# A change to a kernel

A Trainium2 kernel in raw Bass. Each change is traced through the code before it is run; then its result is given, and at the end why.

## The inputs

From the reference program:

~~~python
kernel_name = 'mk_xattn_ffn_d2_seqx_r8_c4bdf8'
~~~

The reference program's inputs, by name, type and shape:

~~~text
x: float32 [16, 64, 512]
ctx_4096: float32 [16, 64, 512]
mask_BxSxS2_ff0: float32 [16, 64, 64]
L0_xattn_wq: float32 [512, 4096]
L0_xattn_wk: float32 [512, 1024]
L0_xattn_wv: float32 [512, 1024]
L0_xattn_wo: float32 [4096, 512]
L0_ffn_w_gate: float32 [1376, 512]
L0_ffn_w_up: float32 [1376, 512]
L0_ffn_w_down: float32 [512, 1376]
L1_xattn_Wq: float32 [512, 4096]
L1_xattn_Wk: float32 [512, 1024]
L1_xattn_Wv: float32 [512, 1024]
L1_xattn_Wo: float32 [4096, 512]
L1_xattn_q_norm_w: float32 [128]
L1_xattn_k_norm_w: float32 [128]
L1_ffn_gamma: float32 [512]
L1_ffn_beta: float32 [512]
L1_ffn_w1: float32 [512, 512]
L1_ffn_b1: float32 [512]
L1_ffn_w3: float32 [512, 512]
L1_ffn_b3: float32 [512]
~~~

## The kernel

This version passes the check below. Parts that the changes do not touch are left out, as marked.

~~~python
from contextlib import ExitStack
import concourse.bass as bass
from concourse import mybir
F32 = mybir.dt.float32
F32R = mybir.dt.float32r
BF16 = mybir.dt.bfloat16
I32 = mybir.dt.int32
ACT = mybir.ActivationFunctionType
ALU = mybir.AluOpType
AX = mybir.AxisListType
P = 128
NB, S, DM = 16, 64, 512
TOK = NB * S
NT = TOK // P
KT = DM // P
HD = 128
NQ, NKV = 32, 8
GROUP = NQ // NKV
BANK = 512
HALF = TOK // BANK
# ... lines 21 to 25 left out
ROUND = 1.5 * 2.0 ** 23
QMAX = 127.0
class Count:
    def __init__(self, sem, per=0, credit=0):
        self.sem, self.per, self.credit = sem, per, credit
    def start(self, eng):
        eng.sem_inc(self.sem, self.credit)
    def need(self, eng, it, n):
        assert n + self.credit > 0
        eng.wait_ge(self.sem, it * self.per + (self.credit + n))
class Chain:
    def __init__(self, eng, sem, per=0):
        self.eng, self.sem, self.per, self.n = eng, sem, per, 0
    def step(self, ins, it=0):
# ... lines 40 to 44 left out
def split_product(eng, out, terms, first=True, last=True):
    n = 0
    for lhs_hi, lhs_lo, rhs_hi, rhs_lo in terms:
        for a, b in ((lhs_hi, rhs_hi), (lhs_lo, rhs_hi), (lhs_hi, rhs_lo)):
            ins = eng.matmul(out, a, b, start=(first and n == 0), stop=(last and n == 3 * len(terms) - 1))
# ... lines 50 to 62 left out
def need(eng, sem, n):
    if n > 0:
        eng.wait_ge(sem, n)
# ... lines 66 to 112 left out
def load_inputs(nc, st, x, q_norm, k_norm, rope_cos, rope_sin, rope_cos_rows, rope_sin_rows):
    with ExitStack() as ctx:
# ... lines 115 to 125 left out
        def _(eng):
# ... lines 127 to 129 left out
            eng.affine_select(out=st.ident[:], in_=st.ident[:], compare_op=ALU.not_equal, fill=1.0,
                              base=0, pattern=[[-1, P]], channel_multiplier=1).then_inc(consts, 1)
# ... lines 132 to 149 left out
def rsqrt(chain, eng, v, y, t, it=0):
    chain.step(eng.tensor_scalar(y.bitcast(I32), v.bitcast(I32), -0.5, RSQRT_SEED, ALU.mult, ALU.add), it)
    for n in range(3):
        chain.step(eng.tensor_tensor(t, y, y, ALU.mult), it)
        chain.step(eng.scalar_tensor_tensor(t, t, -0.5, v, ALU.mult, ALU.mult), it)
        last = eng.scalar_tensor_tensor(y, t, 1.5, y, ALU.add, ALU.mult)
# ... lines 156 to 158 left out
def norm_columns(nc, st, tag, weights, together=False, ctx_t=None):
    with ExitStack() as ctx:
        def sb(name, shape, dt=F32):
            return ctx.enter_context(nc.sbuf_tensor(f"{tag}_{name}", shape, dt))
# ... lines 163 to 167 left out
        xn_done, turned, rounded, drained = (st.sem(f"{tag}_{n}") for n in ("xn", "turned", "rounded", "drained"))
        if ctx_t is not None:
            stage = sb("stage", [P, KT, TOK])
            ctx_landed = [st.sem(f"{tag}_ctx_landed{k}") for k in range(KT)]
# ... lines 172 to 200 left out
        def _(eng):
            chain = Chain(eng, chained)
            def lower(t):
                eng.wait_ge(rounded, t + 1)
                eng.tensor_tensor(dest(st.kv_lo, t), src(t), raw(dest(st.kv_hi, t)), ALU.subtract).then_inc(drained, 1)
            for t in range(NT):
                ins = eng.bn_aggr(agg[:, t], st.stats[:, t])
# ... lines 208 to 210 left out
            def normalise(t):
                if t >= 2:
                    eng.wait_ge(turned, t - 1)
                eng.tensor_scalar(xn[:, t % 2], st.x[:, t], agg[:, t, 0:1], rstd[:, t:t + 1],
                                  ALU.subtract, ALU.mult).then_inc(xn_done, 1)
# ... lines 216 to 224 left out
        def _(eng):
            def round_columns(t):
                eng.wait_ge(turned, t + 1)
                eng.activation(dest(st.kv_hi, t), src(t), ACT.Copy).then_inc(rounded, 1)
            def round_ctx(k):
                eng.wait_ge(ctx_landed[k], 16)
                eng.activation(ctx_dest(st.kv_hi, k), ctx_src(k), ACT.Copy).then_inc(ctx_rounded, 1)
# ... lines 232 to 238 left out
        def _(eng):
            for t in range(NT):
                eng.wait_ge(xn_done, t + 1)
                if t >= 4:
                    eng.wait_ge(drained, t - 3)
                for k in range(KT):
                    last = eng.transpose(cols[t % 4][:, k * P:(k + 1) * P], xn[:, t % 2, k * P:(k + 1) * P],
# ... lines 246 to 260 stand in the diff
        def on_keys(name, shape, dt=F32):
            return scope.enter_context(nc.sbuf_tensor(f"{tag}_{name}", shape, dt, side="right"))
        self.y = on_keys("y", [P, NT, DM])
        self.w_raw = on_keys("w_raw", [P, 2, KT, DM])
        self.w_t, self.x_t = on_keys("w_t", [P, 2, KT, DM], BF16), on_keys("x_t", [P, self.RING, KT, P], BF16)
        self.diag, self.w_row = on_keys("diag", [P, 2, KT, P]), on_keys("w_row", [P, 2, DM])
        self.rows = {name: on_keys(name, [P, DM]) for name in self.row_sources}
        self.w_top, self.w_scale, self.w_inv = (sb(n, [P, 2, KT]) for n in ("w_top", "w_scale", "w_inv"))
        self.agg = sb("agg", [P, NT, 2])
        self.var, self.rstd, self.tmp, self.shift = (sb(n, [P, NT]) for n in ("var", "rstd", "tmp", "shift"))
# ... lines 271 to 305 stand in the diff
        for o in range(KT):
            eng.tensor_scalar(self.w_raw[:, l, o], self.w_raw[:, l, o], self.w_inv[:, l, o:o + 1], ROUND, ALU.mult, ALU.add)\
               .then_inc(self.w_lined, 1)
# ... lines 309 to 320 stand in the diff
        for o in range(KT):
            last = eng.matmul(self.proj[job % 4][:, o * P:(o + 1) * P], self.st.ones[:], self.diag[:, l, o],
                              start=True, stop=True)
# ... lines 324 to 342 stand in the diff
                                     ALU.mult, ALU.add))
        chain.step(rsqrt(chain, eng, self.var[:, some], self.rstd[:, some], self.tmp[:, some]))
# ... lines 345 to 351 stand in the diff
        if t == 0:
            eng.wait_ge(self.rows_landed, 64)
        eng.wait_ge(self.normed, t + 1)
        eng.tensor_tensor(self.y[:, t], self.y[:, t], self.rows["gamma"][:], ALU.mult).then_inc(self.weighted, 1)
    def base(self, eng, t):
        eng.wait_ge(self.normed, t + 1)
        eng.tensor_tensor(self.st.x[:, t], self.st.x[:, t], self.rows["b3"][:], ALU.add).then_inc(self.based, 1)
    def find_scale(self, eng, chain, n):
        l, t = self.ITEMS[n]
        if l == 0:
            eng.wait_ge(self.weighted, t + 1)
            if t == 0:
                eng.wait_ge(self.rows_landed, 64)
            chain.step(eng.tensor_tensor(self.y[:, t], self.y[:, t], self.rows["beta"][:], ALU.add))
        else:
            eng.wait_ge(self.gelued, t + 1)
        one = slice(n, n + 1)
        chain.step(eng.tensor_reduce(self.top[:, one], self.y[:, t], AX.X, ALU.max, apply_absolute_value=True))
        chain.step(eng.tensor_scalar(self.scale[:, one], self.top[:, one], 1.0 / QMAX, 1e-8, ALU.mult, ALU.max))
        eng.reciprocal(self.inv[:, one], self.scale[:, one]).then_inc(self.inverted, 1)
    def round(self, eng, n):
        l, t = self.ITEMS[n]
        eng.wait_ge(self.inverted, n + 1)
# ... lines 375 to 396 stand in the diff
                              start=(k == 0), stop=(k == KT - 1))
        last.then_inc(self.proj_full, 1)
    def dequant(self, eng, n):
# ... lines 400 to 411 stand in the diff
        eng.wait_ge(self.biased, t + 1)
# ... lines 413 to 421 stand in the diff
    TKH = NBH * KL // BANK
    SJ = TJ = TKH
    UNITS = 4 * NKV
    w_hi, w_lo, w_split = weights.hi, weights.lo, weights.split
    def filling(g, n):
# ... lines 427 to 439 left out
    proj_job, turn_job, att_job, turned_by = {}, {}, {}, {}
    def number(*what):
        proj_job[what] = len(proj_job)
        if what[0] in ("kv", "q"):
            turn_job[what] = len(turn_job)
# ... lines 445 to 454 left out
    for u in range(UNITS):
        g, n = divmod(u, 4)
        for i, what in enumerate(filling(g, n)):
            number(*what)
            if i == 0 and not rope and u + 1 < UNITS:
                number("sum", u + 1)
        if u + 2 < UNITS:
            number("q", u + 2, 0), number("q", u + 2, 1)
        for i in range(TJ):
# ... lines 464 to 487 stand in the diff
    with ExitStack() as ctx:
        def sb(name, shape, dt=F32):
            return ctx.enter_context(nc.sbuf_tensor(f"{tag}_{name}", shape, dt))
        def sem(name):
            return st.sem(f"{tag}_{name}")
# ... lines 493 to 508 left out
        proj = [ctx.enter_context(nc.psum_tensor(f"{tag}_proj{i}", [P, BANK], F32)) for i in range(4)]
        sco = [ctx.enter_context(nc.psum_tensor(f"{tag}_sco{i}", [P, BANK], F32)) for i in range(2)]
        att = [ctx.enter_context(nc.psum_tensor(f"{tag}_att{i}", [P, BANK], F32)) for i in range(2)]
        proj_full, proj_drained = sem("proj_full"), sem("proj_drained")
# ... lines 513 to 516 left out
        inverted, normed, v_copied = sem("inverted"), sem("normed"), sem("v_copied")
# ... lines 518 to 533 left out
        def key_bank(g, h, i):
            return sco[(SJ * key_unit(g, h) + i) % 2]
        def att_bank(*what):
            return att[att_job[what] % 2]
        def att_room(*what):
            before = att_job[what] - 2
            kind = att_kind[before] if before >= 0 else None
# ... lines 541 to 555 stand in the diff
        def _(eng):
            if rope:
                for g in range(2):
                    eng.dma_start(mask_sb[64 * g:64 * g + 64], mask.rearrange("b q k -> q b k")).then_inc(mask_landed, 16)
            for n in range(RAW_SLOTS, len(weights.turns)):
# ... lines 561 to 563 left out
            if tail:
                eng.wait_ge(proj_full, proj_job["q", UNITS - 1, 1] + 1)
# ... lines 566 to 568 left out
        def _(eng):
            def kv_job(g, h, j):
# ... lines 571 to 580 left out
                last.then_inc(proj_full, 1)
            def q_job(u, a):
# ... lines 583 to 586 left out
                split_product(eng, proj[job % 4][:], [
                    (heads(w_hi[:, chunk])[:, k], heads(w_lo[:, chunk])[:, k], x_cols(st.kv_hi, k, h), x_cols(st.kv_lo, k, h))
                    for k in range(KT)]).then_inc(proj_full, 1)
            def q_sums(u):
# ... lines 591 to 600 left out
                last.then_inc(proj_full, 1)
            def turn_keys(g, h):
                need(eng, sco_drained, SJ * key_unit(g, h))
# ... lines 604 to 612 left out
            def scores(u):
                g, h = u // 4, u % 4 // 2
                if rope:
                    eng.wait_ge(rotated, turn_job["q", u, 1] + 1)
                else:
                    eng.wait_ge(proj_drained, proj_job["q", u, 1] + 1)
                eng.wait_ge(keys_copied, TKH * (2 * g + h + 1))
                for i in range(SJ):
                    job = u * SJ + i
                    need(eng, sco_drained, job - 1)
                    for c in range(NBH // SJ):
                        b = NBH // SJ * i + c
                        key, cols = slice((NBH * h + b) * KL, (NBH * h + b + 1) * KL), slice(c * KL, (c + 1) * KL)
                        if rope:
                            for a in range(2):
                                last = eng.matmul(sco[job % 2][S * a:S * a + S, cols], q_cols[:, u % 4, b, a, :],
                                                  k_cols[:, key], start=True, stop=True)
                        else:
                            last = eng.matmul(sco[job % 2][:, cols], q_cols[:, u % 4, b, :, :], k_cols[:, key],
                                              start=True, stop=True)
                    last.then_inc(sco_full, 1)
            def turn(u):
                flat = probs[:, u % 2].rearrange("p b k -> p (b k)")
                eng.wait_ge(normed, u + 1)
                for i in range(TJ):
                    turned, out = att_room("turn", u, i)
                    need(eng, turned_copied, turned)
                    need(eng, out_drained, out)
                    if i:
                        eng.wait_ge(normed_late, u + 1)
                    bank = att_bank("turn", u, i)
                    for c in range(4):
                        last = eng.transpose(bank[:, c * P:(c + 1) * P], flat[:, (4 * i + c) * P:(4 * i + c + 1) * P],
                                             st.ident[:])
                    last.then_inc(att_full, 1)
            def weigh(u):
                g, h = u // 4, u % 4 // 2
                room = [att_room("out", u, i) for i in range(2)]
                eng.wait_ge(v_copied, KVH * (2 * g + h + 1))
                if rope:
                    eng.wait_ge(turned_copied, max(turned_by["turn", u, 0] + 1, room[0][0], room[1][0]))
                    need(eng, out_drained, max(room[0][1], room[1][1]))
# ... lines 655 to 663 left out
                for i in range(2):
                    eng.wait_ge(turned_copied, max(turned_by["turn", u, i] + 1, room[i][0]))
                    need(eng, out_drained, room[i][1])
# ... lines 667 to 671 left out
            def project(g, h, t, p):
                job = proj_job["out", g, h, t]
                eng.wait_ge(w_split, weights.ready(g, C_O + 2 * p + 1))
                eng.wait_ge(out_drained, 2 * (4 * g + 2 * h + p + 1))
                if p == 0:
                    room(eng, job)
                last = split_product(eng, proj[job % 4][:], [
                    (o_hi[:, a, 2 * t:2 * t + 2, :], o_lo[:, a, 2 * t:2 * t + 2, :], w_hi[:, C_O + a], w_lo[:, C_O + a])
                    for a in (2 * p, 2 * p + 1)], first=(p == 0), last=(p == 1))
                if p == 1:
                    last.then_inc(proj_full, 1)
# ... lines 683 to 689 left out
            def fill_rest(work):
                for i, what in enumerate(work[1:]):
                    if what[0] == "kv":
                        kv_job(*what[1:])
                        continue
                    if i:
                        project(*what[1:], 0)
                    project(*what[1:], 1)
# ... lines 698 to 708 left out
            for u in range(UNITS - 2):
                scores(u)
                work = filling(*divmod(u, 4))
# ... lines 712 to 715 left out
                turn(u)
                q_job(u + 2, 1)
                if keys_after(u):
                    turn_keys(*keys_after(u))
                weigh(u)
            u, g = UNITS - 2, NKV - 1
            scores(u)
# ... lines 723 to 735 stand in the diff
                weigh(u + 1)
# ... lines 737 to 759 stand in the diff
            def rope_k(g, h, j):
                what = "kv", g, h, j
                job, r, half = proj_job[what], turn_job[what], HD // 2
                bank = proj[job % 4][:].rearrange("p (b w d) -> p b w d", b=2, w=2)
                a, b = (t[:, r % 2, 0:2 * HD].rearrange("p (b d) -> p b d", b=2) for t in (turn_a, turn_b))
                eng.wait_ge(v_copied, KVH * (2 * g + h) + j + 1)
                need(eng, rotated, r - 1)
                eng.tensor_tensor(a, bank[:, :, 0], st.rope_cos_rows[:].unsqueeze(1).broadcast_to([P, 2, HD]), ALU.mult)
                for src, dst in ((half, 0), (0, half)):
                    sin = st.rope_sin_rows[:, dst:dst + half].unsqueeze(1).broadcast_to([P, 2, half])
                    last = eng.tensor_tensor(b[:, :, dst:dst + half], bank[:, :, 0, src:src + half], sin, ALU.mult)
                last.then_inc(proj_drained, 1)
            def rope_q(u, i):
# ... lines 773 to 775 left out
                eng.wait_ge(proj_full, job + 1)
                need(eng, rotated, r - 1)
                eng.tensor_tensor(a, bank, st.rope_cos[:].unsqueeze(1).broadcast_to([P, NBH, S]), ALU.mult)
                for src, dst in ((64, 0), (0, 64)):
                    sin = st.rope_sin[src:src + 64].unsqueeze(1).broadcast_to([64, NBH, S])
                    last = eng.tensor_tensor(b[dst:dst + 64], bank[src:src + 64], sin, ALU.mult)
                last.then_inc(proj_drained, 1)
            def take_k(g, h, j):
# ... lines 784 to 786 left out
                eng.tensor_copy(k_rows[:, 2 * j:2 * j + 2], bank[:, :, 0]).then_inc(proj_drained, 1)
                if j % 2 == 1:
                    i = j // 2
                    eng.tensor_reduce(k_sum[:, 4 * i:4 * i + 4], k_squares[:, i], AX.X, ALU.add).then_inc(k_summed, 1)
# ... lines 791 to 794 left out
            def take_q(u, a):
# ... lines 796 to 799 left out
                eng.tensor_copy(q_cols[:, u % 4, :, a, :], proj[job % 4][:].rearrange("p (b s) -> p b s", s=S))\
                   .then_inc(proj_drained, 1)
            def q_means(u):
# ... lines 803 to 805 left out
                eng.wait_ge(proj_full, job + 1)
                eng.tensor_scalar(q_mean[:, u % 2], proj[job % 4][:, 0:NBH], 1.0 / HD, RMS_EPS, ALU.mult, ALU.add)\
                   .then_inc(proj_drained, 1)
            def q_refine(u):
                if rope:
                    return
                eng.wait_ge(proj_drained, proj_job["sum", u] + 1)
                chain.step(rsqrt(chain, eng, q_mean[:, u % 2], q_rms[:, u % 2], q_tmp[:, u % 2]))
            def scale_scores(u):
                h = u % 4 // 2
                if not rope:
                    for i in range(SJ):
                        job, n = u * SJ + i, NBH // SJ
                        eng.wait_ge(sco_full, job + 1)
                        ins = eng.tensor_reduce(top[:, u % 2, n * i:n * (i + 1)],
# ... lines 821 to 827 left out
                eng.scalar_tensor_tensor(probs[:, u % 2], bank, SM_SCALE, mask_sb[:, NBH * h:NBH * (h + 1)],
                                         ALU.mult, ALU.add).then_inc(sco_drained, 1)
# ... lines 830 to 834 left out
            def add_up(u):
                if rope:
                    eng.wait_ge(expd, u + 1)
                    chain.step(eng.tensor_reduce(total[:, u % 2], probs[:, u % 2], AX.X, ALU.add))
                    eng.reciprocal(total[:, u % 2], total[:, u % 2]).then_inc(inverted, 1)
                    return
                eng.wait_ge(sco_drained, SJ * (u + 1))
                eng.reciprocal(total[:, u % 2], total[:, u % 2]).then_inc(inverted, 1)
                eng.wait_ge(inverted, u + 1)
                half = probs[:, u % 2, NBH // 2:]
                eng.tensor_tensor(half, half, total[:, u % 2, NBH // 2:].unsqueeze(2)
                                  .broadcast_to([P, NBH // 2, KL]), ALU.mult).then_inc(normed_late, 1)
            def out_low(u):
                for i in range(2):
                    eng.wait_ge(out_rounded, 2 * u + i + 1)
                    bank = att_bank("out", u, i)[:].rearrange("p (b g s) -> p b g s", g=2, s=S)
                    eng.tensor_tensor(o_slice(o_lo, u, i), bank, raw(o_slice(o_hi, u, i)), ALU.subtract)\
                       .then_inc(out_drained, 1)
            def add_out(g, h, t):
                job, row = proj_job["out", g, h, t], 4 * h + t
# ... lines 855 to 861 stand in the diff
                        eng.bn_stats(st.stats[:, row], st.x[:, row]).then_inc(st.stats_done, 1)
            def take(what):
                if what[0] == "out":
                    add_out(*what[1:])
                elif rope:
# ... lines 867 to 878 left out
            for u in range(UNITS - 2):
                work = filling(*divmod(u, 4))
# ... lines 881 to 886 left out
                if len(work) > 1:
                    take(work[-1])
                q_refine(u + 1)
                take_q(u + 2, 0)
                take_q(u + 2, 1)
                out_low(u)
            u, g = UNITS - 2, NKV - 1
# ... lines 894 to 903 stand in the diff
                out_low(u)
                add_up(u + 1)
                out_low(u + 1)
# ... lines 907 to 939 stand in the diff
                if g == NKV:
                    return
                for chunk in chunks:
                    weights.round_chunk(eng, weights.turn_of[g, chunk])
            def copy_v(g, h, j):
                job, half, pair = proj_job["kv", g, h, j], 2 * g + h, tile_of(h, j)
                bank = proj[job % 4][:].rearrange("p (b w d) -> p b w d", b=2, w=2)
                eng.wait_ge(proj_full, job + 1)
# ... lines 948 to 951 left out
                eng.activation(v_rows[:, pair:pair + 2], bank[:, :, 1], ACT.Copy).then_inc(v_copied, 1)
            def square_q(u, a):
# ... lines 954 to 956 left out
                eng.wait_ge(proj_full, job + 1)
                eng.activation(squares[:, u % 2, :, a, :], proj[job % 4][:].rearrange("p (b s) -> p b s", s=S), ACT.Square)\
                   .then_inc(q_squared, 1)
            def copy_keys(g, h):
                for i in range(TKH):
                    eng.wait_ge(keys_full, TKH * (2 * g + h) + i + 1)
                    part = slice((TKH * h + i) * BANK, (TKH * h + i + 1) * BANK)
                    eng.activation(k_cols[:, part], key_bank(g, h, i)[:], ACT.Copy,
                                   scale=1.0 if rope else st.qk_norm[:, 0:1]).then_inc(keys_copied, 1)
            def exponentials(u):
# ... lines 967 to 971 left out
                for b in range(NBH):
                    i, c = b // (NBH // SJ), b % (NBH // SJ)
                    one = slice(b, b + 1)
                    ins = eng.activation(probs[:, u % 2, b], sco[(u * SJ + i) % 2][:, c * KL:(c + 1) * KL], ACT.Exp,
                                         bias=low[:, u % 2, one], scale=q_rms[:, u % 2, one],
                                         accum_out=total[:, u % 2, one])
                    if c == NBH // SJ - 1:
                        ins.then_inc(sco_drained, 1)
            def copy_turned(u):
                for i in range(TJ):
                    slot = u % 2 if rope else i
                    eng.wait_ge(att_full, att_job["turn", u, i] + 1)
                    eng.activation(probs_t[:, slot], att_bank("turn", u, i)[:], ACT.Copy).then_inc(turned_copied, 1)
            def round_out(u):
                for i in range(2):
                    eng.wait_ge(att_full, att_job["out", u, i] + 1)
                    bank = att_bank("out", u, i)[:].rearrange("p (b g s) -> p b g s", g=2, s=S)
                    if i == 0:
                        g, h = u // 4, u % 4 // 2
                        done = (g, 0) if h == 1 else (g - 1, 1)
                        if done[0] >= 0:
                            eng.wait_ge(proj_full, proj_job["out", *done, 3] + 1)
                    eng.activation(o_slice(o_hi, u, i), bank, ACT.Copy).then_inc(out_rounded, 1)
# ... lines 995 to 1018 left out
            u = UNITS - 2
            exponentials(u)
            copy_turned(u)
            exponentials(u + 1)
            round_out(u)
            if not tail:
# ... lines 1025 to 1061 stand in the diff
                if g == NKV:
                    return
                for chunk in chunks:
                    weights.split_chunk(eng, weights.turn_of[g, chunk])
            def rotate(*what):
                if not rope:
                    return
                r = turn_job[what]
                eng.wait_ge(proj_drained, proj_job[what] + 1)
# ... lines 1071 to 1078 left out
                eng.tensor_tensor(dst, a, b, ALU.add).then_inc(rotated, 1)
# ... lines 1080 to 1087 left out
            def normalise(u):
                eng.wait_ge(inverted, u + 1)
                n = NBH if rope else NBH // 2
                eng.tensor_tensor(probs[:, u % 2, 0:n], probs[:, u % 2, 0:n],
                                  total[:, u % 2, 0:n].unsqueeze(2).broadcast_to([P, n, KL]), ALU.mult)\
                   .then_inc(normed, 1)
# ... lines 1094 to 1099 left out
            for u in range(UNITS - 2):
                g, n = divmod(u, 4)
                work = [what for what in filling(g, n) if what[0] == "kv"]
# ... lines 1103 to 1117 left out
                    split_w(g, C_O, C_O + 1)
                rotate("q", u + 2, 1)
                if n == 0:
                    split_w(g, C_O + 2, C_O + 3)
            normalise(UNITS - 2)
# ... lines 1123 to 1152 stand in the diff
class FfnWeights:
    def __init__(self, nc, st, scope, tag, w_gate_t, w_up_t, w_down_t):
        self.raw = scope.enter_context(nc.sbuf_tensor(f"{tag}_w_raw", [P, 3, KT * P], F32))
        self.gu_hi, self.gu_lo = (scope.enter_context(nc.sbuf_tensor(f"{tag}_gu_{n}", [P, 2, 2, KT, P], F32R))
                                  for n in ("hi", "lo"))
# ... lines 1158 to 1193 left out
def int_ffn(nc, st, tag, weights):
    QBITS = 128.0
    PAIRS = 2 * HALF
    with ExitStack() as ctx:
        def sb(name, shape, dt=F32):
            return ctx.enter_context(nc.sbuf_tensor(f"{tag}_{name}", shape, dt))
# ... lines 1200 to 1203 left out
        banks = [ctx.enter_context(nc.psum_tensor(f"{tag}_bank{i}", [P, BANK], F32)) for i in range(8)]
# ... lines 1205 to 1208 left out
        pair_drained = count("pair_drained", HALF, PAIRS)
# ... lines 1210 to 1246 left out
        def _(eng):
            def body(c, sub, m, m_next):
# ... lines 1249 to 1252 left out
                for h in range(HALF):
                    pair_full.need(eng, c, h + 1)
                    pair_drained.need(eng, c, h + 1 - HALF)
# ... lines 1256 to 1286 left out
        def _(eng):
# ... lines 1288 to 1290 left out
            def body(c, sub, m, m_next):
                chain.n = 0
                def multiply(h):
                    gated.need(eng, c, h + 1)
                    clipped.need(eng, c, h + 1 - HALF)
                    eng.tensor_tensor(val[:m, h], banks[4 * sub + 2 * h + 1][:m], act[:m, h], ALU.mult)\
                       .then_inc(pair_drained.sem, 1)
# ... lines 1298 to 1346 left out
def build(nc, a, out):
    st = State()
    with ExitStack() as ctx:
        st.sem = lambda name: ctx.enter_context(nc.semaphore(name))
        def sb(name, shape, dt=F32):
            return ctx.enter_context(nc.sbuf_tensor(name, shape, dt))
        st.x = sb("x_rows", [P, NT, DM])
        st.ident, st.ones = sb("ident", [P, P]), sb("ones", [P, P])
        st.qk_norm = sb("qk_norm", [P, 1])
        st.stats = sb("stats", [P, NT, 6])
        st.stats_done = st.sem("stats_done")
# ... lines 1358 to 1362 left out
        with columns_scope("kv0", 2 * TOK) as scope:
            st.rope_cos, st.rope_sin = (scope.enter_context(nc.sbuf_tensor(n, [P, S], F32)) for n in ("rope_cos", "rope_sin"))
            st.rope_cos_rows, st.rope_sin_rows = (
                scope.enter_context(nc.sbuf_tensor(n, [P, HD], F32)) for n in ("rope_cos_rows", "rope_sin_rows"))
# ... lines 1367 to 1395 left out
    for name, given, turn in LAYOUT:
# ... lines 1397 to 1412 left out
~~~

## The check

Each version is built for the chip and then run in the instruction-level simulator with its race detector on. The run must end, and the outputs must be finite and agree with the reference within bounds. A version can fail by a data race, a semaphore race, a deadlock, NaN or inf, wrong values, a read of memory that it has not written, or a refusal by the build. The simulator fills memory that was never written with NaN and refuses most reads of bytes that still belong to an earlier tile.

## Change 1, to the kernel above

~~~diff
--- before.py
+++ after.py
@@ -246,15 +246,18 @@
                                          st.ident[:])
                 last.then_inc(turned, 1)
 class QuantFfn:
-    ITEMS = [(l, HALF * 2 * h + t) for h in range(HALF) for l in range(2) for t in range(HALF * 2)]
+    ITEMS = [(l, t) for l in range(2) for t in range(NT)]
+    FLIPS = [("w", 0, k) for k in range(KT)] + [("x", n) for n in range(7)] + [("w", 1, k) for k in range(KT)] + [
+        ("x", n) for n in range(7, 16)]
     RING = 4
+    LATE = (13, 15)
     def __init__(self, nc, st, scope, tag, gamma, beta, w1, b1, w3, b3, out):
         def sb(name, shape, dt=F32):
             return scope.enter_context(nc.sbuf_tensor(f"{tag}_{name}", shape, dt))
         def sem(name):
             return st.sem(f"{tag}_{name}")
         self.st = st
-        self.at = {item: n for n, item in enumerate(self.ITEMS)}
+        self.flip_of = {what: n for n, what in enumerate(self.FLIPS)}
         self.weights = [w.rearrange("(o p) i -> p o i", p=P) for w in (w1, w3)]
         self.row_sources = {"gamma": gamma, "beta": beta, "b1": b1, "b3": b3}
         self.out_rows = out.rearrange("b s d -> (b s) d").rearrange("(t p) d -> p t d", p=P)
@@ -271,35 +274,38 @@
         self.top, self.scale, self.inv = (sb(n, [P, len(self.ITEMS)]) for n in ("top", "scale", "inv"))
         self.rows_landed, self.out_landed = sem("rows_landed"), sem("out_landed")
         self.w_landed = [sem(f"w_landed{l}") for l in range(2)]
-        self.w_inverted, self.w_lined, self.w_copied = (sem(f"w_{n}") for n in ("inverted", "lined", "copied"))
-        self.diag_done, self.w_rowed = sem("diag_done"), sem("w_rowed")
+        self.w_inverted, self.w_lined = sem("w_inverted"), sem("w_lined")
+        self.diag_done = sem("diag_done")
         self.stats_taken, self.scaled, self.normed = sem("stats_taken"), sem("scaled"), sem("normed")
         self.weighted, self.inverted, self.lined = sem("weighted"), sem("inverted"), sem("lined")
-        self.x_turned, self.x_copied = sem("x_turned"), sem("x_copied")
-        self.biased, self.gelued, self.based, self.summed = sem("biased"), sem("gelued"), sem("based"), sem("summed")
-    def share(self, banks, job_of, room, proj_full, proj_drained, drained):
+        self.flipped, self.copied = sem("flipped"), sem("copied")
+        self.biased, self.gelued, self.based = sem("biased"), sem("gelued"), sem("based")
+        self.summed = [sem("summed"), sem("summed_late")]
+    def share(self, banks, job_of, room, proj_full, proj_drained):
         self.proj, self.turned = banks
-        self.job_of, self.room, self.proj_full, self.proj_drained, self.drained = job_of, room, proj_full, proj_drained, drained
+        self.job_of, self.room, self.proj_full, self.proj_drained = job_of, room, proj_full, proj_drained
     def load(self, eng):
         eng.dma_start(self.w_raw[:, 0], self.weights[0]).then_inc(self.w_landed[0], 16)
         for name, row in self.rows.items():
             eng.dma_start(row[:], self.row_sources[name].partition_broadcast(P)).then_inc(self.rows_landed, 16)
         eng.dma_start(self.w_raw[:, 1], self.weights[1]).then_inc(self.w_landed[1], 16)
     def store(self, eng):
-        stored = 0
-        for l, t in self.ITEMS:
-            if l == 1:
-                stored += 1
-                eng.wait_ge(self.summed, stored)
-                eng.dma_start(self.out_rows[:, t], self.st.x[:, t]).then_inc(self.out_landed, 16)
+        stored = [0, 0]
+        for n in range(NT, 2 * NT):
+            t, late = self.ITEMS[n][1], int(n in self.LATE)
+            stored[late] += 1
+            eng.wait_ge(self.summed[late], stored[late])
+            eng.dma_start(self.out_rows[:, t], self.st.x[:, t]).then_inc(self.out_landed, 16)
         eng.wait_ge(self.out_landed, 16 * NT)
     def scale_weights(self, eng, chain, l):
         eng.wait_ge(self.w_landed[l], 16)
         chain.step(eng.tensor_reduce(self.w_top[:, l], self.w_raw[:, l], AX.X, ALU.max, apply_absolute_value=True))
         chain.step(eng.tensor_scalar(self.w_scale[:, l], self.w_top[:, l], 1.0 / QMAX, 1e-8, ALU.mult, ALU.max))
         eng.reciprocal(self.w_inv[:, l], self.w_scale[:, l]).then_inc(self.w_inverted, 1)
+    def spread_scales(self, eng, l):
+        eng.wait_ge(self.w_inverted, l + 1)
         for o in range(KT):
-            ins = eng.tensor_scalar(self.diag[:, l, o], self.st.ident[:], self.w_scale[:, l, o:o + 1], None, ALU.mult)
+            ins = eng.activation(self.diag[:, l, o], self.st.ident[:], ACT.Copy, scale=self.w_scale[:, l, o:o + 1])
         ins.then_inc(self.diag_done, 1)
     def round_weights(self, eng, l):
         eng.wait_ge(self.w_inverted, l + 1)
@@ -309,12 +315,13 @@
     def turn_weights(self, eng, l):
         eng.wait_ge(self.w_lined, KT * (l + 1))
         for k in range(KT):
-            job = self.job_of["w", l, k]
-            self.room(eng, job)
+            flip = self.flip_of["w", l, k]
+            need(eng, self.copied, flip - 1)
             for o in range(KT):
-                last = eng.transpose(self.proj[job % 4][:, o * P:(o + 1) * P], self.w_raw[:, l, o, k * P:(k + 1) * P],
+                last = eng.transpose(self.turned[flip % 2][:, o * P:(o + 1) * P], self.w_raw[:, l, o, k * P:(k + 1) * P],
                                      self.st.ident[:])
-            last.then_inc(self.proj_full, 1)
+            last.then_inc(self.flipped, 1)
+    def spread_weight_row(self, eng, l):
         job = self.job_of["row", l]
         eng.wait_ge(self.diag_done, l + 1)
         self.room(eng, job)
@@ -324,19 +331,19 @@
         last.then_inc(self.proj_full, 1)
     def copy_weights(self, eng, l):
         for k in range(KT):
-            job = self.job_of["w", l, k]
-            eng.wait_ge(self.proj_full, job + 1)
-            eng.activation(self.w_t[:, l, k], self.proj[job % 4][:], ACT.Copy, bias=-ROUND).then_inc(self.w_copied, 1)
+            flip = self.flip_of["w", l, k]
+            eng.wait_ge(self.flipped, flip + 1)
+            eng.activation(self.w_t[:, l, k], self.turned[flip % 2][:], ACT.Copy, bias=-ROUND).then_inc(self.copied, 1)
     def copy_weight_row(self, eng, l):
         job = self.job_of["row", l]
         eng.wait_ge(self.proj_full, job + 1)
         eng.tensor_copy(self.w_row[:, l], self.proj[job % 4][:]).then_inc(self.proj_drained, 1)
     def take_stats(self, eng, t):
         eng.bn_stats(self.st.stats[:, t], self.st.x[:, t]).then_inc(self.stats_taken, 1)
-    def scale_rows(self, eng, chain, pair):
-        some = slice(2 * pair, 2 * pair + 2)
-        eng.wait_ge(self.stats_taken, 2 * pair + 2)
-        for t in range(2 * pair, 2 * pair + 2):
+    def scale_rows(self, eng, chain, h):
+        some = slice(4 * h, 4 * h + 4)
+        eng.wait_ge(self.stats_taken, 4 * h + 4)
+        for t in range(4 * h, 4 * h + 4):
             ins = eng.bn_aggr(self.agg[:, t], self.st.stats[:, t])
         chain.step(ins)
         chain.step(eng.tensor_scalar(self.var[:, some], self.agg[:, some, 1], 1.0 + LN_EPS, LN_EPS * LN_EPS,
@@ -345,7 +352,7 @@
         eng.scalar_tensor_tensor(self.shift[:, some], self.agg[:, some, 0], -1.0, self.rstd[:, some], ALU.mult, ALU.mult)\
            .then_inc(self.scaled, 1)
     def normalise(self, eng, t):
-        eng.wait_ge(self.scaled, t // 2 + 1)
+        eng.wait_ge(self.scaled, t // 4 + 1)
         eng.activation(self.y[:, t], self.st.x[:, t], ACT.Identity, bias=self.shift[:, t:t + 1],
                        scale=self.rstd[:, t:t + 1]).then_inc(self.normed, 1)
     def weigh(self, eng, t):
@@ -375,22 +382,24 @@
         eng.activation(self.y[:, t], self.y[:, t], ACT.Copy, scale=self.inv[:, n:n + 1], bias=ROUND).then_inc(self.lined, 1)
     def turn(self, eng, n):
         l, t = self.ITEMS[n]
+        flip = self.flip_of["x", n]
         eng.wait_ge(self.lined, n + 1)
-        need(eng, self.x_copied, n - 1)
+        need(eng, self.copied, flip - 1)
         for k in range(KT):
-            last = eng.transpose(self.turned[n % 2][:, k * P:(k + 1) * P], self.y[:, t, k * P:(k + 1) * P], self.st.ident[:])
-        last.then_inc(self.x_turned, 1)
+            last = eng.transpose(self.turned[flip % 2][:, k * P:(k + 1) * P], self.y[:, t, k * P:(k + 1) * P],
+                                 self.st.ident[:])
+        last.then_inc(self.flipped, 1)
     def copy(self, eng, n):
-        eng.wait_ge(self.x_turned, n + 1)
+        flip = self.flip_of["x", n]
+        eng.wait_ge(self.flipped, flip + 1)
         if n >= self.RING:
             eng.wait_ge(self.proj_full, self.job_of["x", n - self.RING] + 1)
-        eng.activation(self.x_t[:, n % self.RING].rearrange("p k n -> p (k n)"), self.turned[n % 2][:], ACT.Copy, bias=-ROUND)\
-           .then_inc(self.x_copied, 1)
+        eng.activation(self.x_t[:, n % self.RING].rearrange("p k n -> p (k n)"), self.turned[flip % 2][:], ACT.Copy, bias=-ROUND)\
+           .then_inc(self.copied, 1)
     def multiply(self, eng, n):
         l, t = self.ITEMS[n]
         job = self.job_of["x", n]
-        eng.wait_ge(self.w_copied, KT * (l + 1))
-        eng.wait_ge(self.x_copied, n + 1)
+        eng.wait_ge(self.copied, max(self.flip_of["x", n], self.flip_of["w", l, KT - 1]) + 1)
         self.room(eng, job)
         for k in range(KT):
             last = eng.matmul(self.proj[job % 4][:], self.x_t[:, n % self.RING, k], self.w_t[:, l, k],
@@ -400,12 +409,12 @@
         l, t = self.ITEMS[n]
         job = self.job_of["x", n]
         eng.wait_ge(self.proj_full, job + 1)
-        eng.wait_ge(self.proj_drained, self.drained(self.job_of["row", l]))
+        eng.wait_ge(self.proj_drained, self.job_of["row", l] + 1)
         eng.scalar_tensor_tensor(self.y[:, t], self.proj[job % 4][:], self.scale[:, n:n + 1], self.w_row[:, l],
                                  ALU.mult, ALU.mult).then_inc(self.proj_drained, 1)
     def bias(self, eng, n):
         l, t = self.ITEMS[n]
-        eng.wait_ge(self.proj_drained, self.drained(self.job_of["x", n]))
+        eng.wait_ge(self.proj_drained, self.job_of["x", n] + 1)
         eng.tensor_tensor(self.y[:, t], self.y[:, t], self.rows["b1"][:], ALU.add).then_inc(self.biased, 1)
     def gelu(self, eng, n):
         l, t = self.ITEMS[n]
@@ -413,9 +422,10 @@
         eng.activation(self.y[:, t], self.y[:, t], ACT.Gelu).then_inc(self.gelued, 1)
     def finish(self, eng, n):
         l, t = self.ITEMS[n]
-        eng.wait_ge(self.proj_drained, self.drained(self.job_of["x", n]))
+        eng.wait_ge(self.proj_drained, self.job_of["x", n] + 1)
         eng.wait_ge(self.based, t + 1)
-        eng.tensor_tensor(self.st.x[:, t], self.st.x[:, t], self.y[:, t], ALU.add).then_inc(self.summed, 1)
+        eng.tensor_tensor(self.st.x[:, t], self.st.x[:, t], self.y[:, t], ALU.add)\
+           .then_inc(self.summed[int(n in self.LATE)], 1)
 def attention(nc, st, tag, rope, weights, mask=None, tail=None):
     KL = S if rope else 2 * S
     KVH = NBH * KL // (2 * P)
@@ -464,24 +474,16 @@
             number_att("turn", u, i)
         for i in range(2):
             number_att("out", u, i)
+    for t in range(4):
+        if tail and t == 2:
+            number("row", 0)
+        number("out", NKV - 1, 1, t)
     if tail:
-        for k in range(KT):
-            number("w", 0, k)
-        number("row", 0)
-    for t in range(4):
-        number("out", NKV - 1, 1, t)
-        if tail:
-            number("x", t)
-    if tail:
-        for k in range(KT):
-            number("w", 1, k)
-        number("row", 1)
-        for n in range(4, len(tail.ITEMS)):
+        for n in range(len(tail.ITEMS)):
+            if n == 6:
+                number("row", 1)
             number("x", n)
     att_kind = list(att_job)
-    proj_kind = list(proj_job)
-    def drained(job):
-        return sum(what[0] != "w" for what in proj_kind[:job + 1])
     def keys_after(u):
         g, n = divmod(u, 4)
         return (g, 1) if n == 1 else (g + 1, 0) if n == 3 and g + 1 < NKV else None
@@ -541,15 +543,9 @@
             turned = turned_by[kind] + 1 if kind in turned_by else 0
             return turned, (2 * kind[1] + kind[2] + 1 if kind and kind[0] == "out" else 0)
         def room(eng, job):
-            if job < 4:
-                return
-            before = proj_kind[job - 4]
-            if before[0] == "w":
-                eng.wait_ge(tail.w_copied, KT * before[1] + before[2] + 1)
-            else:
-                eng.wait_ge(proj_drained, drained(job - 4))
+            need(eng, proj_drained, job - 3)
         if tail:
-            tail.share((proj, sco), proj_job, room, proj_full, proj_drained, drained)
+            tail.share((proj, sco), proj_job, room, proj_full, proj_drained)
         def tile_of(h, j):
             return KVH * 2 * h + 2 * j
         @block.sync
@@ -723,13 +719,13 @@
             work = filling(g, 2)
             fill_first(work)
             q_sums(u + 1)
-            fill_rest(work[:3])
-            scores(u + 1)
-            turn(u)
-            for p in range(2):
-                project(g, 0, 3, p)
-            weigh(u)
             if not tail:
+                fill_rest(work[:3])
+                scores(u + 1)
+                turn(u)
+                for p in range(2):
+                    project(g, 0, 3, p)
+                weigh(u)
                 for t in range(4):
                     project(g, 1, t, 0)
                 turn(u + 1)
@@ -737,23 +733,40 @@
                 for t in range(4):
                     project(g, 1, t, 1)
                 return
-            tail.turn_weights(eng, 0)
+            fill_rest(work[:2])
+            scores(u + 1)
+            for p in range(2):
+                project(g, 0, 2, p)
+            turn(u)
+            for p in range(2):
+                project(g, 0, 3, p)
+            weigh(u)
+            project(g, 1, 0, 0)
+            project(g, 1, 1, 0)
             turn(u + 1)
             weigh(u + 1)
             eng.wait_ge(sco_drained, SJ * UNITS)
+            tail.turn_weights(eng, 0)
+            tail.spread_weight_row(eng, 0)
+            project(g, 1, 0, 1)
+            project(g, 1, 1, 1)
+            for p in range(2):
+                project(g, 1, 2, p)
             tail.turn(eng, 0)
-            for t in range(4):
-                for p in range(2):
-                    project(g, 1, t, p)
-                if t < 3:
-                    tail.turn(eng, t + 1)
-                tail.multiply(eng, t)
-            tail.turn_weights(eng, 1)
-            tail.turn(eng, 4)
-            for n in range(4, len(tail.ITEMS)):
-                if n + 1 < len(tail.ITEMS):
-                    tail.turn(eng, n + 1)
+            tail.turn(eng, 1)
+            for p in range(2):
+                project(g, 1, 3, p)
+            tail.multiply(eng, 0)
+            tail.multiply(eng, 1)
+            tail.turn(eng, 2)
+            tail.turn(eng, 3)
+            for n in range(2, len(tail.ITEMS)):
                 tail.multiply(eng, n)
+                if n + 2 == 7:
+                    tail.turn_weights(eng, 1)
+                    tail.spread_weight_row(eng, 1)
+                if n + 2 < len(tail.ITEMS):
+                    tail.turn(eng, n + 2)
         @block.vector
         def _(eng):
             chain = Chain(eng, chained)
@@ -855,7 +868,7 @@
                 eng.wait_ge(proj_full, job + 1)
                 eng.tensor_tensor(st.x[:, row], proj[job % 4][:], st.x[:, row], ALU.add).then_inc(proj_drained, 1)
                 if g == NKV - 1:
-                    eng.wait_ge(proj_drained, drained(job))
+                    eng.wait_ge(proj_drained, job + 1)
                     if tail:
                         tail.take_stats(eng, row)
                     else:
@@ -894,10 +907,10 @@
             scale_scores(u)
             add_out(g, 0, 0)
             q_means(u + 1)
-            add_out(g, 0, 1)
-            add_up(u)
-            q_refine(u + 1)
             if not tail:
+                add_out(g, 0, 1)
+                add_up(u)
+                q_refine(u + 1)
                 add_out(g, 0, 2)
                 scale_scores(u + 1)
                 add_out(g, 0, 3)
@@ -907,33 +920,38 @@
                 for t in range(4):
                     add_out(g, 1, t)
                 return
+            add_up(u)
+            q_refine(u + 1)
+            add_out(g, 0, 1)
+            scale_scores(u + 1)
             tail.scale_weights(eng, chain, 0)
+            add_up(u + 1)
+            out_low(u)
+            add_out(g, 0, 2)
+            add_out(g, 0, 3)
             tail.scale_rows(eng, chain, 0)
-            add_out(g, 0, 2)
-            scale_scores(u + 1)
-            add_out(g, 0, 3)
+            out_low(u + 1)
+            tail.find_scale(eng, chain, 0)
+            add_out(g, 1, 0)
+            add_out(g, 1, 1)
+            tail.copy_weight_row(eng, 0)
+            tail.find_scale(eng, chain, 1)
+            add_out(g, 1, 2)
+            add_out(g, 1, 3)
             tail.scale_rows(eng, chain, 1)
-            out_low(u)
-            add_up(u + 1)
-            tail.copy_weight_row(eng, 0)
-            tail.find_scale(eng, chain, 0)
-            tail.find_scale(eng, chain, 1)
-            out_low(u + 1)
-            tail.scale_weights(eng, chain, 1)
             tail.find_scale(eng, chain, 2)
             tail.find_scale(eng, chain, 3)
-            for t in range(4):
-                add_out(g, 1, t)
-                tail.dequant(eng, t)
-                if t % 2 == 1:
-                    tail.scale_rows(eng, chain, 2 + t // 2)
-            tail.copy_weight_row(eng, 1)
-            AHEAD = 3
-            for n in range(4, len(tail.ITEMS) + AHEAD):
+            tail.dequant(eng, 0)
+            tail.dequant(eng, 1)
+            tail.scale_weights(eng, chain, 1)
+            for n in range(4, len(tail.ITEMS) + 2):
                 if n < len(tail.ITEMS):
                     tail.find_scale(eng, chain, n)
-                if n - AHEAD >= 4:
-                    tail.dequant(eng, n - AHEAD)
+                if n - 2 == 6:
+                    tail.copy_weight_row(eng, 1)
+                tail.dequant(eng, n - 2)
+                if n - 2 in tail.LATE:
+                    tail.finish(eng, n - 2)
         @block.scalar
         def _(eng):
             def round_w(g, *chunks):
@@ -1025,37 +1043,31 @@
                 copy_turned(u + 1)
                 round_out(u + 1)
                 return
-            tail.normalise(eng, 0)
-            tail.normalise(eng, 1)
+            tail.spread_scales(eng, 0)
+            copy_turned(u + 1)
+            round_out(u + 1)
             tail.copy_weights(eng, 0)
-            tail.normalise(eng, 2)
-            tail.normalise(eng, 3)
-            copy_turned(u + 1)
+            for t in range(4):
+                tail.normalise(eng, t)
             tail.round(eng, 0)
-            round_out(u + 1)
             tail.round(eng, 1)
             tail.copy(eng, 0)
+            tail.copy(eng, 1)
+            for t in range(4, NT):
+                tail.normalise(eng, t)
             tail.round(eng, 2)
-            tail.copy(eng, 1)
             tail.round(eng, 3)
             tail.copy(eng, 2)
-            tail.gelu(eng, 0)
             tail.copy(eng, 3)
-            tail.normalise(eng, 4)
-            tail.normalise(eng, 5)
-            tail.gelu(eng, 1)
-            tail.gelu(eng, 2)
-            tail.normalise(eng, 6)
-            tail.normalise(eng, 7)
-            tail.gelu(eng, 3)
-            tail.copy_weights(eng, 1)
-            tail.round(eng, 4)
             for n in range(4, len(tail.ITEMS)):
-                if n + 1 < len(tail.ITEMS):
-                    tail.round(eng, n + 1)
+                tail.round(eng, n)
+                if n - 4 < NT:
+                    tail.gelu(eng, n - 4)
+                if n == 6:
+                    tail.spread_scales(eng, 1)
+                if n == 7:
+                    tail.copy_weights(eng, 1)
                 tail.copy(eng, n)
-                if n - 2 in range(8, 12):
-                    tail.gelu(eng, n - 2)
         @block.gpsimd
         def _(eng):
             def split_w(g, *chunks):
@@ -1123,30 +1135,27 @@
             if not tail:
                 normalise(UNITS - 1)
                 return
+            normalise(UNITS - 1)
             tail.round_weights(eng, 0)
-            tail.weigh(eng, 0)
-            tail.weigh(eng, 1)
-            normalise(UNITS - 1)
-            tail.weigh(eng, 2)
-            tail.weigh(eng, 3)
-            tail.round_weights(eng, 1)
+            for t in range(4):
+                tail.weigh(eng, t)
             for t in range(4):
                 tail.base(eng, t)
-            tail.bias(eng, 0)
-            tail.bias(eng, 1)
             tail.weigh(eng, 4)
             tail.weigh(eng, 5)
+            tail.bias(eng, 0)
+            tail.weigh(eng, 6)
+            tail.bias(eng, 1)
+            tail.weigh(eng, 7)
+            tail.round_weights(eng, 1)
             tail.bias(eng, 2)
             tail.bias(eng, 3)
-            tail.weigh(eng, 6)
-            tail.weigh(eng, 7)
-            for i in range(4):
-                tail.base(eng, 4 + i)
-                tail.finish(eng, 4 + i)
-            for n in range(8, 12):
+            for n in range(4, NT):
+                tail.base(eng, n)
                 tail.bias(eng, n)
-            for n in range(12, 16):
-                tail.finish(eng, n)
+            for n in range(NT, 2 * NT):
+                if n not in tail.LATE:
+                    tail.finish(eng, n)
 CF = (INTER + P - 1) // P
 WIDE = INTER // P
 REST = INTER - WIDE * P
~~~

### Trace

1. The diff, hunk by hunk.
 - `ITEMS` becomes all l=0 rows then all l=1 rows. `FLIPS` and `LATE` are new.
 - Semaphores: `flipped`/`copied` replace four old ones, and `summed` becomes a pair. `drained` goes.
 - `spread_scales` moves the diagonal to ScalarE. Weight transposes move from `proj` to the `turned` banks (`sco`). `spread_weight_row` is split off.
 - `scale_rows` works on four rows, so `normalise` waits `t // 4 + 1`.
 - `turn`, `copy`, `multiply`, `dequant`, `bias`, `finish` get new counts.
 - Job numbers: out0, out1, row 0, out2, out3, then x0..x5, row 1, x6..x15.
 - `room` becomes `need(eng, proj_drained, job - 3)`.
 - The tail programs of TensorE, VectorE, ScalarE and GpSimd are reordered.

2. Do the flip numbers match both engines? `FLIPS` gives w0 = 0..3, x0..x6 = 4..10, w1 = 11..14, x7..x15 = 15..23. TensorE issues `turn_weights(eng, 0)`, turns 0 to 3, then turn n+2 after multiply n; at n=5 (`n + 2 == 7`) it puts weights 1 before turn 7. ScalarE copies weights 0, copies 0 to 3, then 4, 5, 6, and at n=7 weights 1 before `copy(7)`. The same order holds on both. Flip 15 uses bank 1 and waits `copied >= 14`, which is flip 13, the bank's previous user. The last, flip 23, waits 22, which is flip 21. This closes.

3. Are the `sco` banks free for flip 0? `eng.wait_ge(sco_drained, SJ * UNITS)` stands before `turn_weights(eng, 0)`. Flips 0 and 1 have no copy wait of their own, so that line covers them.

4. Ring and weights: `copy(4)` reuses x_t slot 0 and waits `proj_full` of x0. `multiply(8)` waits max(16, 14)+1 = 17 copies, covering both its rows and w1. ScalarE makes all these copies in order. This closes, given that `proj_full` counts x jobs in order; that count comes next.

5. `proj_full` is one counter incremented by TensorE, and a reader of job j waits j+1. It names job j only if increments come in job order. Let J be the number of `("out", 7, 1, 0)`; the code gives out1 = J+1, row 0 = J+2, out2 = J+3, out3 = J+4, x0 = J+5.
 The earlier jobs, out(7,0,0..3) and the sum for u=31, are issued before: `q_sums(u + 1)`, `fill_rest(work[:2])`, then projects for t=2 and t=3. The printed part of that stretch agrees with the numbering; `fill_first` is left out. After them the count is J.

6. The TensorE order afterwards is `project(g, 1, 0, 0)`, `project(g, 1, 1, 0)`, `turn(u + 1)`, `weigh(u + 1)`, weight turns, `tail.spread_weight_row(eng, 0)`, `project(g, 1, 0, 1)`, `project(g, 1, 1, 1)`, projects for 2 and 3. In `project` only `if p == 1: last.then_inc(proj_full, 1)` counts. The first increments therefore are:
 - row 0 (job J+2) raises the count to J+1;
 - out0 (job J) raises it to J+2;
 - out1 (job J+1) raises it to J+3;
 - out2, J+4; out3, J+5; x0, J+6.
 From out2 on, order and number agree again, so step 4 stands. The first three are rotated.

7. Who reads under those counts? VectorE's `add_out(g, 1, 0)` does `eng.wait_ge(proj_full, job + 1)`, which is J+1. Row 0 meets that. It then reads `proj[job % 4]`, bank J%4, into `st.x[:, 4]`. The bank then holds only the p=0 half of the accumulation; the p=1 matmuls into it come later on TensorE. `add_out(g, 1, 1)` waits J+2, which is out0's increment, while out1's second half follows. `copy_weight_row(eng, 0)` waits J+3, after row 0, so that one is safe.

8. Does something else order the p=1 matmuls of out0 before that read? Before it VectorE runs `out_low(u + 1)` and `find_scale(eng, chain, 0)`. `project(g, 1, 0, 1)` itself waits `out_drained >= 2*(28+2+0+1) = 62`, or 64 for t=0,p=1: 2*(28+2+1+1) = 64, reached by `out_low(31)`. That orders VectorE before TensorE, the wrong direction. `find_scale(0)` waits `weighted >= 1`, whose chain is GpSimd `weigh(0)`, ScalarE `normalise(0)`, `copy_weights(0)`, `flipped >= 4`: TensorE's weight turns, issued before the row spread. So the chain ends ahead of the p=1 matmuls and never touches them. No wait on VectorE's path names `project(g, 1, 0, 1)`.

9. Is the PSUM access a real conflict? The Trainium skill's PSUM page says a TensorE write and a VectorE read of the same bank and quadrant at once raise a collision, and must be guarded by semaphore. Here write and read are the same 2 KiB bank, all 128 partitions. In time, `find_scale(0)` gives TensorE several operations' head start, so values may come out right on one schedule, but nothing enforces it. If the read came early, x rows 4 and 5 would lack half a sum.

10. Other places. Bank reuse: row 0 waits `proj_drained >= J-1`, i.e. jobs to J-2 drained, and VectorE drains jobs in numeric order (out0, out1, row 0, out2, ...), so `room` is sound. Row 1 at J+11 is issued after multiply 5 and read before `dequant(6)`: right order. `summed` is split so that VectorE's items 13 and 15 and GpSimd's others have separate counters, each with one incrementer; `store` counts each.

11. Deadlock: `project(g, 1, 0, 1)` needs `out_low(31)`, needing ScalarE `round_out(31)`, which stands after `spread_scales(0)` and before `copy_weights(0)`; w_inverted comes earlier on VectorE. In the loop, VectorE `find_scale(8)` needs `gelu(0)`, which ScalarE does at n=4 after `bias(0)`; `dequant(6)` needs `turn(7)` first, needing `round(7)` and `find_scale(7)`, already issued. No cycle shows. `spread_scales` writes SBUF from ScalarE with a per-partition scale, which is legal.

12. Weighing: the flips, ring, drains and stores close. The one open place is certain on every schedule as a missing order: `add_out(g, 1, 0)` and `add_out(g, 1, 1)` accept counts supplied by row 0 and out0 while out0's and out1's last matmuls remain unordered against the reads. The increments all come from one in-order engine, so the wait's meaning is fixed; what is unordered is the PSUM access. The forecast is a data race reported on the `proj` bank, ahead of any value comparison.

Verdict before the run: it fails with a data race (chance of passing: 5 in 100).

### Result

The version failed with a data race.

~~~text
PsumBankConflict: PSUM bank conflict (core 0): DVE READ(att1_proj0) and the earlier PE WRITE(att1_proj0) both use PSUM bank 0, partitions 0-31, and nothing orders them: the earlier instruction is PE instruction #9046 and engine DVE is only synchronized with PE instructions through #9040.
Prior Instruction I-14215 :  PE Matmult out=[dt.float32@att1_proj0_set:[[512, 128], [1, 512]]] in=[dt.float32r@att1_w_lo_set+4608:[[5120, 128], [1, 512]], dt.float32r@att1_o_hi_set+1536:[[2048, 128], [1, 128]]] start_tensor_calc=False stop_tensor_calc=True tile_size=(128, 128) tile_position=(0, 0)  update:S[att1_proj_full]++1
Current Instruction I-16476 : DVE TensorTensor wait:S[att1_proj_full]>=221 out=[dt.float32@x_rows_set+2048:[[4096, 128], [1, 512]]] in=[dt.float32@att1_proj0_set:[[512, 128], [1, 512]], dt.float32@x_rows_set+2048:[[4096, 128], [1, 512]]] op=AluOpType.add  update:S[att1_proj_drained]++1
~~~

## Trying a fix

Steps 6 to 8 already found this. DVE #I-16476 is `add_out(g, 1, 0)`, waiting for 221, so J = 220 and the bank is `att1_proj0`; PE #9046 is the last p=1 matmul. Row 0 supplies the 221st increment. `spread_weight_row` must follow out1's p=1 half, which also mends `add_out(g, 1, 1)`.

~~~diff
--- before.py
+++ after.py
@@ -748,7 +748,7 @@
             eng.wait_ge(sco_drained, SJ * UNITS)
             tail.turn_weights(eng, 0)
-            tail.spread_weight_row(eng, 0)
             project(g, 1, 0, 1)
             project(g, 1, 1, 1)
+            tail.spread_weight_row(eng, 0)
             for p in range(2):
                 project(g, 1, 2, p)
~~~

The increments now come as out0, out1, row 0, out2, out3, which is both the job order and the order in which VectorE drains. Row 0 still needs only J-1 drains. The p=1 halves wait for `out_low(31)`, which stands before `copy_weight_row(eng, 0)`, so no cycle appears. Row 1 already follows x5. The remaining risk is a fault that the first one hid, likely in memory shared with left-out lines or in the reordered tail. Chance of passing: 84 in 100.

The patched version passed the check.

The run confirms that `add_out(g, 1, 0)` and `add_out(g, 1, 1)` now wait for their own jobs' increments; it was not run on a chip. The patch cures the fault by restoring job order and keeps the rest of the change. It gives up the row spread's place ahead of the p=1 halves: its matmuls now also stand behind their wait for `out_low(31)`. Row 1 needed no mending.

## Why change 1 failed

A wait for a count of j+1 covers job j only if job j's increment is among the first j+1; increments in job order secure that. In the code, `project` increments only at `if p == 1`, so after the change the increments of row 0 and out0 met the waits of `add_out(g, 1, 0)` and `add_out(g, 1, 1)`. Before the change, `turn_weights` spread row 0 ahead of these jobs and its number came first too. The Trainium skill's PSUM page makes the overlap a hardware collision with wrong reads; an early read could also take half a sum.

The trace in hindsight. The forecast was right; steps 6 and 7 decided it.

Step 8 is false where `project(g, 1, 0, 1)` "itself waits `out_drained >= 2*(28+2+0+1) = 62`": with p=1 the value is 2*(28+2+1+1) = 64, as its own next words give; 62 belongs to p=0.

Step 9's "several operations' head start" is a guess about timing. Step 5 rested partly on the left-out `fill_first`; the reported count and bank agree with its numbering. The result bears out step 8's finding that no other wait covers the read. The second reader, `add_out(g, 1, 1)`, was not reported; the patched version orders it too.

To carry over. When a change reorders the producers that share one counting semaphore, list the increments in issue order and compare them with the job numbers the readers wait on. Count an accumulation split into halves only where its last half increments.
